# A change to a kernel

A Trainium2 kernel in raw Bass. Each change is traced through the code before it is run; then its result is given, and at the end why.

## The inputs

From the reference program:

~~~python
kernel_name = 'mk_vit_tower_postln_d2_tok_img1024_r4_964632'
~~~

The reference program's inputs, by name, type and shape:

~~~text
x: float32 [4, 512, 256, 4]
L0_tok_W0: float32 [512, 256]
L0_tok_W1: float32 [512, 256]
L0_tok_Wo: float32 [256, 512]
L0_attn_Wq: float32 [256, 256]
L0_attn_bq: float32 [256]
L0_attn_Wk: float32 [256, 256]
L0_attn_bk: float32 [256]
L0_attn_Wv: float32 [256, 256]
L0_attn_bv: float32 [256]
L0_attn_Wo: float32 [256, 256]
L0_attn_bo: float32 [256]
L0_ffn_w_gate: float32 [1024, 256]
L0_ffn_w_up: float32 [1024, 256]
L0_ffn_w_down: float32 [256, 1024]
L1_attn_Wq: float32 [256, 256]
L1_attn_bq: float32 [256]
L1_attn_Wk: float32 [256, 256]
L1_attn_bk: float32 [256]
L1_attn_Wv: float32 [256, 256]
L1_attn_bv: float32 [256]
L1_attn_Wo: float32 [256, 256]
L1_attn_bo: float32 [256]
L1_ffn_wg: float32 [256, 8]
L1_ffn_fc1_w: float32 [8, 1024, 256]
L1_ffn_fc1_b: float32 [8, 1024]
L1_ffn_fc2_w: float32 [8, 1024, 256]
L1_ffn_fc2_b: float32 [8, 256]
L1_ffn_ln_gamma: float32 [256]
L1_ffn_ln_beta: float32 [256]
~~~

## The kernel

This version passes the check below. Parts that the changes do not touch are left out, as marked.

~~~python
from contextlib import ExitStack
import concourse.bass as bass
import numpy as np
from concourse import mybir
F32 = mybir.dt.float32
BF16 = mybir.dt.bfloat16
U32 = mybir.dt.uint32
ALU = mybir.AluOpType
ACT = mybir.ActivationFunctionType
AX = mybir.AxisListType
P = 128
B, S, D = 4, 512, 256
N = B * S
KD = D // P
NT = S // P
NTT = N // P
DE = 512
ME = DE // P
H, DH = 16, 16
SLOT = 32
HG = P // SLOT
NG = H // HG
HB = P // DH
NB = H // HB
Q_PARTS = (0, 0, 1, 0, 2, 1)
K_PARTS = (0, 1, 0, 2, 0, 1)
KS = len(Q_PARTS) * DH
KM = KS + 3
HALF_WINDOW = 64
I0 = 1024
MI = I0 // P
E, HE = 8, 1024
MH = HE // P
CAP = 2 * int(1.25 * ((N + E - 1) // E))
CT = CAP // P
ROWS = E * CAP
HC = CAP // 2
EPS_LN = 1e-5
EPS_Q = 1e-5
EPS_GATE = 1.1920929e-07
MAGIC = 1.5 * 2.0 ** 23
MASKED = -1.0e30
C_ID, C_TRI, C_ONE, C_REV, C_IDX, C_END = 0, 128, 256, 384, 512, 640
M_CAUSAL, M_WINDOW, M_END = 0, S, S + 2 * P
WINDOW, CAUSAL = 0, 1
LAG, TURN = 5, 2
def q_range(kind, kt):
    if kind == CAUSAL:
        return kt * P, S
    return max(0, kt * P - HALF_WINDOW), min(S, (kt + 1) * P + HALF_WINDOW)
def k_range(kind, t):
    if kind == CAUSAL:
        return 0, (t + 1) * P
    return max(0, t * P - HALF_WINDOW), min(S, (t + 1) * P + HALF_WINDOW)
def build(nc, xT, w01, wtok, wattn, wo, battn, brow, wq0, wdn, wgate, consts, masks, w1, w2, b1, b2, lnrow, out):
    disp = nc.dram_tensor("dispatched_rows", (ROWS, D), F32, kind="Internal").ap()
    ydram = nc.dram_tensor("expert_rows", (ROWS + P, D), F32, kind="Internal").ap()
    ctx = ExitStack()
    with ctx:
        def sb(name, shape, dt=F32):
            return ctx.enter_context(nc.sbuf_tensor(name, shape, dt))
        def sem(name):
            return ctx.enter_context(nc.semaphore(name))
        cst = sb("cst", [P, C_END])
# ... lines 65 to 74 left out
        qdn = sb("qdn", [P, MI, D], BF16)
        gatew = sb("gatew", [P, KD, E])
        h3 = sb("h3", [P, NTT, D])
        logits = sb("logits", [P, NTT, E])
        x_sb = sb("x_sb", [P, KD, S])
        h = sb("h", [P, NT, D])
        res = sb("res", [P, NT, D])
        hT = sb("hT", [P, KD, S])
        att = sb("att", [P, NT, D])
        attT = sb("attT", [P, KD, S])
        lnx = att
        stat = sb("stat", [P, 4, 6])
        mv = sb("mv", [P, NTT, 2])
        rstd = sb("rstd", [P, NTT, 2])
        small = sb("small", [P, 32])
        wsc = sb("wsc", [P, 16])
        neg_half = sb("neg_half", [P, 4])
        ident = cst[:, C_ID:C_ID + P]
        ones = cst[:, C_ONE:C_ONE + P]
        ps = ctx.enter_context(nc.psum_tensor("ps", [P, 8, 512], F32))
        def bank(i):
            return ps[:, i, :]
        for_x, for_tok, for_attn, for_ffn, for_cst = (sem(n) for n in (
            "for_x", "for_tok", "for_attn", "for_ffn", "for_cst"))
        prep = sem("prep")
        prep_act = sem("prep_act")
        prep_pe = sem("prep_pe")
        prep_pool = sem("prep_pool")
        zeroed = sem("zeroed")
        routed = sem("routed")
        route_pe = sem("route_pe")
        route_act = sem("route_act")
        dve_route = sem("dve_route")
        scattered = sem("scattered")
        gathered = sem("gathered")
        pos_first = sem("pos_first")
        stored = sem("stored")
        wa_in = sem("wa_in")
        go = [sem(f"go{i}") for i in range(3)]
        arrived = sem("arrived")
        bs = {n: sem(n) for n in (
            "gu_mm", "relu_done", "hid_done", "h0_mm", "h0_done",
            "hT_mm0", "hT_done0", "hT_mm1", "hT_done1", "hT_mm2", "hT_done2",
            "fq_done", "fq_mm", "fqT_done", "fgu_mm", "fsq_done", "fh_done", "fq2_done", "fq2_mm", "fq2T_done",
            "fdn_mm", "lg_mm", "lg_done", "x_in", "keep_done", "dve_chain", "act_chain", "pool_chain")}
        for l in range(2):
            for n in ("qk_mm", "ev_done", "p1_done", "rest_done", "p2_done", "part_done", "stack_in0", "stack_in1",
                      "nmax_in0", "nmax_in1", "nparts_done", "nrow_done", "v_mm", "v_done", "s_mm", "max_done", "nm_mm",
                      "st_mm", "exp_done", "sel_done", "pv_mm", "ot_done", "ob_mm", "o_done", "oT_mm", "oT_done",
                      "pr_mm", "res_done"):
                bs[f"{n}{l}"] = sem(f"{n}{l}")
        for l in range(3):
            for n in ("lns_done", "var_done", "rstd_done", "ln_done"):
                bs[f"{n}{l}"] = sem(f"{n}{l}")
        batch_range = range(arrived.num, max(s.num for s in bs.values()) + 1)
        assert len(batch_range) == len(bs) + 1
        e_arrived = sem("e_arrived")
        es = {n: sem(n) for n in ("wb_in", "xT_mm", "xT_done", "f1_mm", "silu_done", "f2_mm", "y_done", "y_out",
                                  "wa_next")}
        expert_range = range(e_arrived.num, max(s.num for s in es.values()) + 1)
        assert len(expert_range) == len(es) + 1
        c_arrived = sem("c_arrived")
        cs = {n: sem(n) for n in ("mix_done", "hb_done", "n1_done", "pos_done", "cvar_done", "crstd_done", "cn_done", "out_done", "c_chain",
                                  "fin_done")}
        combine_range = range(c_arrived.num, max(s.num for s in cs.values()) + 1)
        assert len(combine_range) == len(cs) + 1
        def turn_ends(eng, gate, turn, counter, clear=None):
            if clear is not None:
                eng.wait_ge(counter, 4)
                eng.sem_clear(clear)
                eng.sem_inc(gate, 1)
            else:
                eng.sem_inc(counter, 1)
                eng.wait_ge(gate, turn + 1)
        with ExitStack() as c2:
            def sb2(name, shape, dt=F32):
                return c2.enter_context(nc.sbuf_tensor(name, shape, dt))
            relu_g = att[:, :, :].rearrange("p (a t) d -> p a (t d)", a=2)
            hid = sb2("hid", [P, ME, S])
            qs = sb2("qs", [P, H, S], BF16)
            ks = sb2("ks", [P, H, S], BF16)
            proj = sb2("proj", [P, 2, S])
            parts = sb2("parts", [P, 2 * NB, 3, S], BF16)
            vaug = sb2("vaug", [P, NT, H * SLOT])
            nmax = sb2("nmax", [P, 2, HG, NT])
            nrest = sb2("nrest", [P, HG, NT])
            nparts = sb2("nparts", [P, 2, NT, 3 * HG], BF16)
            nrows = sb2("nrows", [3 * HG, 2, S], BF16)
            junk = sb2("junk", [P, 2, S], BF16)
            probs = sb2("probs", [P, 3, HG, S])
            oT = sb2("oT", [P, NG, S])
            rsum = sb2("rsum", [P, NT, H])
            fq = sb2("fq", [P, D])
            fqb = sb2("fqb", [P, 2, D], BF16)
            fqT = sb2("fqT", [P, 2, KD, P], BF16)
            fr = hid[:, 0:2, :].rearrange("p a n -> p (a n)")
            fsq = hid[:, 2:4, :].rearrange("p a n -> p (a n)")
            fh = sb2("fh", [P, I0])
            fq2 = sb2("fq2", [P, I0], BF16)
            fq2T = sb2("fq2T", [P, MI, P], BF16)
            zero_rows = h3[:, NTT - 2:NTT, :]
            wgu_f = [v[:, :, :].rearrange("p g s -> p (g s)").bitcast(F32)[:, 0:KD * I0] for v in (qs, ks)]
            wdn_f = oT[:, :, :].rearrange("p g s -> p (g s)")
            with nc.Block() as block:
                @block.sync
                def _(sp):
                    for n in range(2):
                        sp.dma_start(wgu_f[n], wq0[n]).then_inc(for_ffn, 16)
                    sp.dma_start(wdn_f, wdn).then_inc(for_ffn, 16)
                    for k in range(KD):
                        sp.dma_start(tokw[:, k, :], w01[:, k, :]).then_inc(for_tok, 16)
                        sp.dma_start(x_sb[:, k, :], xT[0, k * P:(k + 1) * P, 0:S]).then_inc(for_x, 16)
                    sp.dma_start(tokwo[:, :, :], wtok).then_inc(for_tok, 16)
                    sp.wait_ge(prep_pool, 1)
                    for c in range(ROWS // (2 * P)):
                        sp.dma_start(disp[c * 2 * P:(c + 1) * 2 * P, :].rearrange("(p r) d -> p r d", r=2),
                                     zero_rows).then_inc(zeroed, 16)
                    sp.dma_start(ydram[ROWS:ROWS + P, :], zero_rows[:, 0, :]).then_inc(zeroed, 16)
                    def stack(l):
                        for blk in range(NB):
                            for part, ready in enumerate(("p1_done", "p2_done", "part_done")):
                                for is_k in range(2):
                                    i = 2 * blk + is_k
                                    sp.wait_ge(bs[f"{ready}{l}"], i + 1)
                                    dst, order = (ks, K_PARTS) if is_k else (qs, Q_PARTS)
                                    for r in range(len(order)):
                                        if order[r] == part:
                                            sp.dma_start(dst[r * DH:(r + 1) * DH, blk * HB:(blk + 1) * HB, :],
                                                         parts[:, i, part, :]).then_inc(bs[f"stack_in{blk}{l}"], 16)
                        for g in range(NG):
                            sp.wait_ge(bs[f"nrow_done{l}"], g + 1)
                            sp.dma_start(qs[KS:KM, g * HG:(g + 1) * HG, :], nrows[:, g % 2, :]
                                         ).then_inc(bs[f"nmax_in{g % 2}{l}"], 16)
                    with sp.Fori(0, B) as b:
                        sp.wait_ge(bs["gu_mm"], ME)
                        sp.dma_start(x_sb[:, :, :], xT[0, :, bass.ds((b + 1) % B * S, S)].rearrange(
                            "(k p) n -> p k n", p=P)).then_inc(bs["x_in"], 16)
                        stack(0)
                        stack(1)
                        sp.wait_ge(bs["x_in"], 16)
                        turn_ends(sp, go[0], b, arrived, clear=batch_range)
                @block.gpsimd
                def _(pool):
                    pool.memset(zero_rows[:, :, :], 0.0).then_inc(prep_pool, 1)
                    pool.memset(neg_half[:, :], -0.5)
                    pool.memset(vaug[:, :, :], 0.0).then_inc(prep_pool, 1)
                    pool.wait_ge(prep_pool, 2)
                    pool.memset(vaug[:, :, :].rearrange("p t (h s) -> p (t h) s", s=SLOT)[:, :, DH:DH + 1],
                                1.0).then_inc(prep_pool, 1)
                    def second_parts(l):
                        for i in range(2 * NB):
                            pool.wait_ge(bs[f"rest_done{l}"], i + 1)
                            pool.tensor_copy(parts[:, i, 1, :], proj[:, i % 2, :]).then_inc(bs[f"p2_done{l}"], 1)
                    def residual(l, ready, count):
                        for t in range(NT):
                            if ready is not None:
                                pool.wait_ge(bs[ready], count + t)
                            pool.tensor_tensor(res[:, t, :], h[:, t, :], ar[l][:, D:2 * D],
                                               ALU.add).then_inc(bs[f"res_done{l}"], 1)
                    def select(kind, l):
                        for u in range(NG * NT):
                            kt = u % NT
                            lo, hi = q_range(kind, kt)
                            pool.wait_ge(bs[f"exp_done{l}"], 2 * u + 2)
                            cuts = []
                            if kind == CAUSAL:
                                cuts.append((0, P, 0, 1, -1))
                            else:
                                cut = kt * P + HALF_WINDOW - lo
                                cuts.append((0, cut, lo - kt * P + HALF_WINDOW, 1, -1))
                                cuts.append((cut, hi - lo, 0, -1, 1))
                            for i, (a, z, base, step, mult) in enumerate(cuts):
                                part = probs[:, u % 3, :, a:z]
                                ins = pool.affine_select(out=part, in_=part, compare_op=ALU.is_ge, fill=0.0,
                                                         base=base, pattern=[[0, HG], [step, z - a]],
                                                         channel_multiplier=mult)
                            ins.then_inc(bs[f"sel_done{l}"], 1)
                    def rstds(n, rows):
                        for t in range(rows):
                            pool.wait_ge(bs[f"var_done{n}"], t + 1)
                            pool.tensor_tensor(rstd[:, t, 0:1], mv[:, t, 1:2], neg_half[:, 0:1],
                                               ALU.pow).then_inc(bs[f"rstd_done{n}"], 1)
                    with pool.Fori(0, B) as b:
                        pool.wait_ge(for_attn, 16 * 8)
                        second_parts(0)
                        residual(0, "h0_done", 1)
                        select(WINDOW, 0)
                        rstds(0, NT)
                        rstds(1, NT)
                        second_parts(1)
                        residual(1, "ln_done1", 1)
                        select(CAUSAL, 1)
                        rstds(2, NT)
                        pool.wait_ge(zeroed, 16 * (ROWS // (2 * P) + 1))
                        for t in range(NT):
                            pool.wait_ge(bs["ln_done2"], t + 1)
                            pool.tensor_copy(h3[:, bass.ds(b * NT + t, 1), :], h[:, t:t + 1, :]
                                             ).then_inc(bs["keep_done"], 1)
                        pool.wait_ge(bs["keep_done"], NT)
                        turn_ends(pool, go[0], b, arrived)
                @block.scalar
                def _(act):
                    act.dma_start(cst[:, :], consts).then_inc(for_cst, 16)
                    act.dma_start(fh[:, 0:M_END], masks).then_inc(for_cst, 16)
                    for l in range(2):
                        act.dma_start(aw[l][:, :, :], wattn[l]).then_inc(for_attn, 16)
                        act.dma_start(awo[l][:, :, :], wo[l]).then_inc(for_attn, 16)
                        act.dma_start(ab[l][:, :], battn[l]).then_inc(for_attn, 16)
                        act.dma_start(ar[l][:, :], brow[l]).then_inc(for_attn, 16)
                    act.dma_start(gatew[:, :, :], wgate).then_inc(for_cst, 16)
                    def turned(n, l):
                        for t in range(NT):
                            act.wait_ge(bs[f"hT_mm{n}"], t + 1)
                            act.activation(hT[:, :, t * P:(t + 1) * P],
                                           bank(6 + t % 2)[:, 0:KD * P].rearrange("p (k n) -> p k n", k=KD),
                                           ACT.Copy).then_inc(bs[f"hT_done{n}"], 1)
                    def attention(kind, l):
                        for i in range(2 * NB):
                            act.wait_ge(bs[f"qk_mm{l}"], i + 1)
                            if i >= 2:
                                act.wait_ge(bs[f"part_done{l}"], i - 1)
                            kw = dict(bias=ab[l][:, i:i + 1], scale=1.0 if i % 2 else DH ** -0.5)
                            act.activation(proj[:, i % 2, :], bank(i % 4), ACT.Identity,
                                           **kw).then_inc(bs[f"ev_done{l}"], 1)
                            act.activation(parts[:, i, 0, :], bank(i % 4), ACT.Identity,
                                           **kw).then_inc(bs[f"p1_done{l}"], 1)
                        def maxima_rows(g):
                            act.wait_ge(bs[f"nm_mm{l}"], g + 1)
                            if g >= 2:
                                act.wait_ge(bs[f"nmax_in{g % 2}{l}"], 16 * (g // 2))
                            act.activation(nrows[:, g % 2, :], bank(7).bitcast(BF16)[0:3 * HG, 0:S],
                                           ACT.Copy).then_inc(bs[f"nrow_done{l}"], 1)
                        for u in range(NG * NT):
                            g, kt = divmod(u, NT)
                            lo, hi = q_range(kind, kt)
                            if u == 0:
                                maxima_rows(0)
                            if u >= 3:
                                act.wait_ge(bs[f"pv_mm{l}"], u - 2)
                            for half in range(2):
                                v = 2 * u + half
                                pair = 2 * (1 - half)
                                if (v + LAG - TURN) % (2 * NT) == 0 and v < 2 * NT * (NG - 1):
                                    maxima_rows((v + LAG - TURN) // (2 * NT))
                                act.wait_ge(bs[f"st_mm{l}"], v + 1)
                                act.activation(probs[:, u % 3, pair:pair + 2, 0:hi - lo],
                                               ps[:, 2 * (v % 2):2 * (v % 2) + 2, 0:hi - lo],
                                               ACT.Exp).then_inc(bs[f"exp_done{l}"], 1)
                            if kt == 1 and g:
                                act.wait_ge(bs[f"pv_mm{l}"], NT * g)
                                act.activation(oT[:, g - 1, :], bank(6), ACT.Copy).then_inc(bs[f"ot_done{l}"], 1)
                        act.wait_ge(bs[f"pv_mm{l}"], NT * NG)
                        act.activation(oT[:, NG - 1, :], bank(6), ACT.Copy).then_inc(bs[f"ot_done{l}"], 1)
                        for t in range(NT):
                            act.wait_ge(bs[f"oT_mm{l}"], t + 1)
                            act.activation(attT[:, :, t * P:(t + 1) * P],
                                           bank(6 + t % 2)[:, 0:KD * P].rearrange("p (k n) -> p k n", k=KD),
                                           ACT.Copy).then_inc(bs[f"oT_done{l}"], 1)
                    with act.Fori(0, B) as b:
                        for m in range(ME):
                            act.wait_ge(bs["gu_mm"], m + 1)
                            if m >= 2:
                                act.wait_ge(bs["hid_done"], m - 1)
                            act.activation(relu_g[:, m % 2, :], bank(2 * (m % 2)),
                                           ACT.Relu).then_inc(bs["relu_done"], 1)
                        turned(0, 0)
                        act.wait_ge(for_attn, 16 * 8)
                        attention(WINDOW, 0)
                        def gate_squares(t):
                            act.wait_ge(bs["fq_mm"], t + 1)
                            if t >= 2:
                                act.wait_ge(bs["fgu_mm"], t - 1)
                            act.activation(fqT[:, t % 2, :, :],
                                           bank(6 + t % 2).bitcast(BF16)[:, 0:KD * P].rearrange(
                                               "p (k n) -> p k n", k=KD), ACT.Copy).then_inc(bs["fqT_done"], 1)
                            act.wait_ge(bs["fgu_mm"], t + 1)
                            act.activation(hid[:, 0:2, :], ps[:, 0:2, :],
                                           ACT.Relu).then_inc(bs["act_chain"], 1)
                            act.wait_ge(bs["act_chain"], t + 1)
                            if t:
                                act.wait_ge(bs["fh_done"], t)
                            act.activation(fsq, fr, ACT.Square).then_inc(bs["fsq_done"], 1)
                        gate_squares(0)
                        for t in range(NT):
                            if t + 1 < NT:
                                gate_squares(t + 1)
                            act.wait_ge(bs["fq2_mm"], t + 1)
                            if t:
                                act.wait_ge(bs["fdn_mm"], t)
# ... lines 364 to 372 left out
                def _(pe):
# ... lines 374 to 384 left out
                    def attention(kind, l, hT_ready):
# ... lines 386 to 405 left out
                        def scores(g, t, pair):
# ... lines 407 to 410 left out
                            for j in (pair, pair + 1):
# ... lines 412 to 414 left out
                                hd = g * HG + j
                                mm(bank(4 + j % 2)[:, 0:hi - lo], qs[0:KS, hd, t * P:(t + 1) * P],
                                   ks[0:KS, hd, lo:hi], start=True, stop=True).then_inc(bs[f"s_mm{l}"], 1)
                        def maxima(g):
                            pe.wait_ge(bs[f"nparts_done{l}"], g + 1)
# ... lines 420 to 425 left out
                        def scores_T(g, kt, half):
# ... lines 427 to 434 left out
                            for i in range(2):
                                j = pair + i
                                hd = g * HG + j
                                ins = mm(bank(2 * (v % 2) + i)[:, 0:hi - lo], ks[0:KM, hd, kt * P:(kt + 1) * P],
                                         qs[0:KM, hd, lo:hi], start=True, stop=True)
                            ins.then_inc(bs[f"st_mm{l}"], 1)
                        def values(g, kt):
# ... lines 442 to 479 left out
                        def heads_turn(t):
                            pe.wait_ge(bs[f"o_done{l}"], t + 1)
                            if t >= 2:
                                pe.wait_ge(bs[f"oT_done{l}"], t - 1)
                            for k in range(KD):
                                ins = pe.transpose(bank(6 + t % 2)[:, k * P:(k + 1) * P],
                                                   att[:, t, k * P:(k + 1) * P], ident)
                            ins.then_inc(bs[f"oT_mm{l}"], 1)
                        def project(t):
                            pe.wait_ge(bs[f"oT_done{l}"], t + 1)
                            if t >= 2:
                                pe.wait_ge(bs[f"lns_done{2 * l}"], t - 1)
                            for k in range(KD):
                                ins = mm(bank(t % 2)[:, 0:D], attT[:, k, t * P:(t + 1) * P], awo[l][:, k, :],
                                         start=(k == 0), stop=(k == KD - 1))
                            ins.then_inc(bs[f"pr_mm{l}"], 1)
                        for s in range(NT + 2):
                            if s < NT:
                                heads_back(s)
                            if 1 <= s < NT + 1:
                                heads_turn(s - 1)
                            if s >= 2:
                                project(s - 2)
                    pe.wait_ge(prep, 1)
                    mm(bank(7)[:, 0:4], ones, wsc[:, 0:4], start=True, stop=True).then_inc(prep_pe, 1)
                    pe.wait_ge(for_x, 16 * 2)
                    pe.wait_ge(for_tok, 16 * 3)
                    pe.wait_ge(for_cst, 16 * 3)
                    pe.wait_ge(prep_pool, 3)
                    pe.wait_ge(prep, 2)
                    with pe.Fori(0, B) as b:
                        for m in range(ME):
                            if m >= 2:
                                pe.wait_ge(bs["hid_done"], m - 1)
                            for n in range(2):
                                c = n * DE + m * P
                                for k in range(KD):
                                    ins = mm(bank(2 * (m % 2) + n), tokw[:, k, c:c + P], x_sb[:, k, :],
                                             start=(k == 0), stop=(k == KD - 1))
                            ins.then_inc(bs["gu_mm"], 1)
                        turn0 = turn(0, "h0_done")
                        pe.wait_ge(bs["hid_done"], ME)
                        for t in range(NT + 1):
                            if t < NT:
                                if t >= 2:
                                    pe.wait_ge(bs["h0_done"], t - 1)
                                for m in range(ME):
                                    ins = mm(bank(4 + t % 2)[:, 0:D], hid[:, m, t * P:(t + 1) * P], tokwo[:, m, :],
                                             start=(m == 0), stop=(m == ME - 1))
                                ins.then_inc(bs["h0_mm"], 1)
                            if t:
                                turn0(t - 1)
                        pe.wait_ge(for_attn, 16 * 8)
                        attention(WINDOW, 0, "hT_done0")
                        def f_turn(t):
                            pe.wait_ge(bs["fq_done"], t + 1)
                            if t >= 2:
                                pe.wait_ge(bs["fqT_done"], t - 1)
                            for k in range(KD):
                                ins = pe.transpose(bank(6 + t % 2).bitcast(BF16)[:, k * P:(k + 1) * P],
                                                   fqb[:, t % 2, k * P:(k + 1) * P], identb[:, :])
                            ins.then_inc(bs["fq_mm"], 1)
                        def f_up(t):
                            pe.wait_ge(bs["fqT_done"], t + 1)
                            if t:
                                pe.wait_ge(bs["fh_done"], t)
                            else:
                                pe.wait_ge(bs["lns_done0"], NT)
                            for n in range(4):
                                for k in range(KD):
                                    ins = mm(bank(n), fqT[:, t % 2, k, :], qgu[:, k, n * 512:(n + 1) * 512],
                                             start=(k == 0), stop=(k == KD - 1))
                            ins.then_inc(bs["fgu_mm"], 1)
                        def f_turn2(t):
                            pe.wait_ge(bs["fq2_done"], t + 1)
# ... lines 555 to 576 left out
                            f_down(t)
                        for t in range(NT):
                            turn1(t)
                        attention(CAUSAL, 1, "hT_done1")
                        turn2 = turn(2, "ln_done2")
                        for t in range(NT):
                            turn2(t)
                        pe.wait_ge(bs["hT_done2"], NT)
                        for t in range(NT):
                            for k in range(KD):
                                ins = mm(bank(4)[:, t * E:(t + 1) * E], hT[:, k, t * P:(t + 1) * P], gatew[:, k, :],
                                         start=(k == 0), stop=(k == KD - 1))
                        ins.then_inc(bs["lg_mm"], 1)
                        pe.wait_ge(bs["lg_mm"], 1)
                        turn_ends(pe, go[0], b, arrived)
                @block.vector
                def _(dve):
                    done = [0]
                    def link(ins):
                        done[0] += 1
                        ins.then_inc(bs["dve_chain"], 1)
                        dve.wait_ge(bs["dve_chain"], done[0])
                    dve.wait_ge(for_ffn, 16 * 3)
                    dve.wait_ge(for_cst, 48)
                    dve.wait_ge(prep_pool, 3)
                    link(dve.memset(wsc[:, :], 0.0))
                    ws = (wgu_f[0], wgu_f[1], wdn_f)
                    for n, w in enumerate(ws):
                        ins = dve.tensor_reduce(wsc[:, n:n + 1], w, AX.X, ALU.add, apply_absolute_value=True)
                    ins.then_inc(prep, 1)
                    dve.tensor_copy(identb[:, :], ident)
                    dve.tensor_copy(maskb[:, :], fh[:, 0:M_END])
                    dve.tensor_copy(trib[:, :], cst[:, C_TRI:C_TRI + 2 * P])
                    dve.wait_ge(prep_pe, 1)
                    link(dve.tensor_scalar(wsc[:, 4:8], bank(7)[:, 0:4], 1.0 / (I0 * D), EPS_Q, ALU.mult, ALU.max))
                    link(dve.reciprocal(wsc[:, 8:12], wsc[:, 4:8]))
                    for n, w in enumerate(ws):
                        q = qgu[:, :, n * I0:(n + 1) * I0] if n < 2 else qdn[:, :, :]
                        link(dve.tensor_scalar(w, w, wsc[:, 8 + n:9 + n], MAGIC, ALU.mult, ALU.add))
                        link(dve.tensor_scalar(w, w, MAGIC + 1.0, MAGIC - 1.0, ALU.min, ALU.max))
                        link(dve.tensor_scalar(q, w.rearrange("p (k n) -> p k n", k=q.shape[1]), MAGIC, None,
                                               ALU.subtract))
                    link(dve.tensor_tensor(wsc[:, 12:13], wsc[:, 4:5], wsc[:, 4:5], ALU.mult))
                    link(dve.tensor_tensor(wsc[:, 12:13], wsc[:, 12:13], wsc[:, 5:6], ALU.mult))
                    link(dve.tensor_scalar(wsc[:, 13:14], wsc[:, 6:7], 1.0 / 127.0, None, ALU.mult))
                    dve.wait_ge(for_attn, 16 * 8)
                    for l in range(2):
                        ab_q = ab[l][:, :].rearrange("p (b c) -> p b c", c=2)[:, :, 0:1]
                        link(dve.tensor_scalar(ab_q, ab_q, DH ** -0.5, None, ALU.mult))
                    link(dve.memset(ks[KS:KM, :, :], 1.0))
                    dve.nop().then_inc(prep, 1)
                    dve.sem_clear(bs["dve_chain"])
                    done[0] = 0
                    def ln_sum(n, t, psum, res_in, scale=None):
                        o = lnx[:, t, :]
                        if scale is None:
                            ins = dve.tensor_tensor(o, psum, res_in, ALU.add)
                        else:
                            ins = dve.scalar_tensor_tensor(o, psum, scale, res_in, ALU.mult, ALU.add)
                        ins.then_inc(bs[f"lns_done{n}"], 1)
                        dve.wait_ge(bs[f"lns_done{n}"], t + 1)
                        link(dve.bn_stats(stat[:, t % 2, :], o))
                        link(dve.bn_aggr(mv[:, t, :], stat[:, t % 2, :]))
                        dve.tensor_scalar(mv[:, t, 1:2], mv[:, t, 1:2], EPS_LN, None,
                                          ALU.add).then_inc(bs[f"var_done{n}"], 1)
                    def ln_out(n, t):
                        dve.wait_ge(bs[f"rstd_done{n}"], t + 1)
                        dve.tensor_scalar(h[:, t, :], lnx[:, t, :], mv[:, t, 0:1], rstd[:, t, 0:1], ALU.subtract,
                                          ALU.mult).then_inc(bs[f"ln_done{n}"], 1)
                    def attention(kind, l):
                        def remainders(blk):
                            for i in range(2 * blk, 2 * blk + 2):
# ... lines 649 to 706 left out
                    def quant(t):
                        c = small[:, 8 * (t % 4):8 * (t % 4) + 8]
                        dve.wait_ge(bs["ln_done0"], t + 1)
                        link(dve.tensor_reduce(c[:, 0:1], h[:, t, :], AX.X, ALU.max, apply_absolute_value=True))
                        link(dve.tensor_scalar(c[:, 0:1], c[:, 0:1], EPS_Q, 1.0 / 127.0, ALU.max, ALU.mult))
                        link(dve.reciprocal(c[:, 1:2], c[:, 0:1]))
                        link(dve.tensor_scalar(fq[:, :], h[:, t, :], c[:, 1:2], MAGIC, ALU.mult, ALU.add))
                        if t >= 2:
                            dve.wait_ge(bs["fq_mm"], t - 1)
                        dve.tensor_scalar(fqb[:, t % 2, :], fq[:, :], MAGIC, 127.0, ALU.subtract,
                                          ALU.min).then_inc(bs["fq_done"], 1)
                        link(dve.tensor_tensor(c[:, 2:3], c[:, 0:1], c[:, 0:1], ALU.mult))
                        link(dve.tensor_tensor(c[:, 2:3], c[:, 2:3], c[:, 0:1], ALU.mult))
                        link(dve.tensor_tensor(c[:, 2:3], c[:, 2:3], wsc[:, 12:13], ALU.mult))
# ... lines 721 to 725 left out
                                          ALU.mult).then_inc(bs["fh_done"], 1)
                        dve.wait_ge(bs["fh_done"], t + 1)
                        link(dve.tensor_reduce(c[:, 3:4], fh[:, :], AX.X, ALU.max, apply_absolute_value=True))
                        link(dve.tensor_tensor(c[:, 3:4], c[:, 3:4], c[:, 2:3], ALU.mult))
                        link(dve.tensor_scalar(c[:, 3:4], c[:, 3:4], EPS_Q, None, ALU.max))
                        link(dve.reciprocal(c[:, 4:5], c[:, 3:4]))
                        link(dve.tensor_tensor(c[:, 4:5], c[:, 4:5], c[:, 2:3], ALU.mult))
                        link(dve.tensor_scalar(c[:, 4:5], c[:, 4:5], 127.0, None, ALU.mult))
                        link(dve.tensor_tensor(c[:, 5:6], c[:, 3:4], wsc[:, 13:14], ALU.mult))
                        link(dve.tensor_scalar(fh[:, :], fh[:, :], c[:, 4:5], MAGIC, ALU.mult, ALU.add))
                        if t:
                            dve.wait_ge(bs["fq2_mm"], t)
                        dve.tensor_scalar(fq2[:, :], fh[:, :], MAGIC, 127.0, ALU.subtract,
                                          ALU.min).then_inc(bs["fq2_done"], 1)
                    with dve.Fori(0, B) as b:
                        for m in range(ME):
                            dve.wait_ge(bs["relu_done"], m + 1)
                            dve.tensor_tensor(hid[:, m, :], bank(2 * (m % 2) + 1), relu_g[:, m % 2, :],
                                              ALU.mult).then_inc(bs["hid_done"], 1)
                        for t in range(NT):
                            dve.wait_ge(bs["h0_mm"], t + 1)
                            dve.tensor_copy(h[:, t, :], bank(4 + t % 2)[:, 0:D]).then_inc(bs["h0_done"], 1)
                        dve.wait_ge(for_attn, 16 * 8)
                        attention(WINDOW, 0)
                        quant(0)
                        quant(1)
                        hidden(0)
                        for t in range(NT):
                            if t + 2 < NT:
                                quant(t + 2)
                            if t + 1 < NT:
                                hidden(t + 1)
                            dve.wait_ge(bs["fdn_mm"], t + 1)
                            ln_sum(1, t, bank(5)[:, 0:D], h[:, t, :], scale=small[:, 8 * t + 5:8 * t + 6])
                            ln_out(1, t)
                        attention(CAUSAL, 1)
                        dve.wait_ge(bs["lg_mm"], 1)
                        dve.tensor_copy(logits[:, bass.ds(b * NT, NT), :],
                                        bank(4)[:, 0:NT * E].rearrange("p (t e) -> p t e", e=E)
                                        ).then_inc(bs["lg_done"], 1)
                        dve.wait_ge(bs["lg_done"], 1)
                        turn_ends(dve, go[0], b, arrived)
                        done[0] = 0
        with ExitStack() as c3:
            def sb3(name, shape, dt=F32):
                return c3.enter_context(nc.sbuf_tensor(name, shape, dt))
            R = {n: sb3(f"r_{n}", [P, NTT, E]) for n in ("e", "p", "q", "m0", "m1", "t0")}
# ... lines 773 to 794 left out
            with nc.Block() as block:
                def load_weights(eng, e, s, sem_):
                    eng.dma_start(w1s[:, s, :, :], w1[bass.ds(e, 1), :, :, :].rearrange("o p k n -> p (o k) n")
                                  ).then_inc(sem_, 16)
                    eng.dma_start(w2s[:, s, :, :], w2[bass.ds(e, 1), :, :, :].rearrange("o p k n -> p (o k) n")
                                  ).then_inc(sem_, 16)
                    eng.dma_start(b2s[:, s, :], b2[bass.ds(e, 1), :, :].rearrange("o p n -> p (o n)")
                                  ).then_inc(sem_, 16)
                def load_rows(eng, e, s, sem_):
                    eng.dma_start(dx[:, s, :, :], dx_v[bass.ds(e, 1), :, :, :].rearrange("o p t d -> p (o t) d")
                                  ).then_inc(sem_, 16)
                @block.sync
                def _(sp):
                    sp.dma_start(b1s[:, :, :], b1).then_inc(wa_in, 16)
                    sp.dma_start(lnr[:, :], lnrow).then_inc(wa_in, 16)
                    load_weights(sp, 0, 0, wa_in)
                    sp.wait_ge(scattered, 16 * 2 * NTT)
                    load_rows(sp, 0, 0, wa_in)
                    with sp.Fori(0, E // 2) as i:
                        load_weights(sp, i * 2 + 1, 1, es["wb_in"])
                        load_rows(sp, i * 2 + 1, 1, es["wb_in"])
                        nxt = (i * 2 + 2) % E
                        sp.wait_ge(es["f2_mm"], CT)
                        sp.wait_ge(es["y_done"], CT)
                        load_weights(sp, nxt, 0, es["wa_next"])
                        load_rows(sp, nxt, 0, es["wa_next"])
                        for j in range(2):
                            sp.wait_ge(es["y_done"], CT * (j + 1))
                            sp.dma_start(y_v[bass.ds(i * 2 + j, 1), :, :, :].rearrange("o p t d -> p (o t) d"),
                                         ysb[:, :, :]).then_inc(es["y_out"], 16)
                        sp.wait_ge(es["y_out"], 32)
                        sp.wait_ge(es["wa_next"], 64)
                        turn_ends(sp, go[1], i, e_arrived, clear=expert_range)
                @block.gpsimd
                def _(pool):
                    pool.wait_ge(routed, 1)
                    for t in range(NTT):
                        for k in range(2):
                            pool.indirect_dma_start(
                                out=disp, out_offset=bass.IndirectOffsetOnAxis(ap=posu[:, k, t:t + 1], axis=0),
                                in_=h3[:, t, :], in_offset=None, bounds_check=ROWS - 1,
                                oob_is_err=False).then_inc(scattered, 16)
                    with pool.Fori(0, E // 2) as i:
                        turn_ends(pool, go[1], i, e_arrived)
# ... lines 839 to 887 left out
                def _(act):
                    act.wait_ge(route_act, 1)
                    act.activation(R["e"][:, :, :], R["t0"][:, :, :], ACT.Exp).then_inc(route_act, 1)
                    act.wait_ge(wa_in, 16 * 6)
                    with act.Fori(0, E // 2) as i:
                        for s in range(2):
                            for m in range(MH):
                                n = s * MH + m
                                act.wait_ge(es["f1_mm"], n + 1)
                                if m == 0 and s:
                                    act.wait_ge(es["f2_mm"], CT)
                                act.activation(hTe[:, m, :].rearrange("p (a n) -> p a n", a=2),
                                               ps[:, 2 * (n % 2):2 * (n % 2) + 2, 0:HC], ACT.Silu,
                                               bias=b1s[:, bass.ds(i * 2 + s, 1), m:m + 1].rearrange(
                                                   "p a b -> p (a b)")).then_inc(es["silu_done"], 1)
                        act.wait_ge(es["silu_done"], 2 * MH)
                        turn_ends(act, go[1], i, e_arrived)
                @block.vector
                def _(dve):
                    done = [0]
                    def link(ins):
                        done[0] += 1
                        ins.then_inc(dve_route, 1)
                        dve.wait_ge(dve_route, done[0])
                    def bc(v):
                        return v.rearrange("p (t o) -> p t o", o=1).to_broadcast([P, NTT, E])
# ... lines 914 to 923 left out
                    for k in range(2):
# ... lines 925 to 934 left out
                        if k == 0:
                            link(dve.tensor_scalar(R["t0"][:, :, :], m[:, :, :], -4.0, None, ALU.mult))
                            link(dve.tensor_tensor(R["q"][:, :, :], cur[:, :, :], R["t0"][:, :, :], ALU.add))
                            cur = R["q"]
                    dve.nop().then_inc(route_pe, 1)
                    link(dve.tensor_tensor(rc[:, 5, :], rc[:, 3, :], rc[:, 4, :], ALU.add))
                    link(dve.tensor_scalar(rc[:, 5, :], rc[:, 5, :], EPS_GATE, None, ALU.max))
# ... lines 942 to 1007 left out
                def _(sp):
                    with sp.Fori(0, B) as b:
                        sp.wait_ge(cs["fin_done"], NT)
                        sp.dma_start(outv[bass.ds(b, 1), :, :, :].rearrange("o p t d -> p (o t) d"),
                                     n2).then_inc(cs["out_done"], 16)
                        sp.wait_ge(cs["out_done"], 16)
                        turn_ends(sp, go[2], b, c_arrived, clear=combine_range)
                @block.gpsimd
                def _(pool):
                    def gather(t):
                        for k in range(2):
                            pool.indirect_dma_start(
                                out=y_at[k][:, t, :], out_offset=None, in_=ydram,
                                in_offset=bass.IndirectOffsetOnAxis(ap=pos_turn[:, k, t:t + 1], axis=0)
                            ).then_inc(gathered, 16)
                    pool.tensor_copy(pos_turn[:, :, :], posu[:, :, 0:NT]).then_inc(pos_first, 1)
                    pool.wait_ge(pos_first, 1)
                    for t in range(NT):
                        gather(t)
                    with pool.Fori(0, B) as b:
                        pool.wait_ge(gathered, (b + 1) * (16 * 2 * NT))
                        pool.tensor_copy(pos_turn[:, :, :], posu[:, :, bass.ds((b + 1) % B * NT, NT)]
                                         ).then_inc(cs["pos_done"], 1)
                        for t in range(NT):
                            pool.tensor_tensor(hb[:, t:t + 1, :], h3[:, bass.ds(b * NT + t, 1), :],
                                               lnr[:, D:2 * D].rearrange("p (o d) -> p o d", o=1),
                                               ALU.add).then_inc(cs["hb_done"], 1)
                        for t in range(2 * NT):
                            if t < NT:
                                if t == 0:
                                    pool.wait_ge(cs["pos_done"], 1)
                                pool.wait_ge(cs["mix_done"], NT + t + 1)
                                gather(t)
                            pool.wait_ge(cs["cvar_done"], t + 1)
                            pool.tensor_tensor(rstd[:, t, 0:1], mv[:, t, 1:2], neg_half[:, 0:1],
                                               ALU.pow).then_inc(cs["crstd_done"], 1)
                        pool.wait_ge(cs["crstd_done"], 2 * NT)
                        turn_ends(pool, go[2], b, c_arrived)
                    pool.wait_ge(gathered, 16 * 2 * (NTT + NT))
                @block.scalar
                def _(act):
                    with act.Fori(0, B) as b:
                        turn_ends(act, go[2], b, c_arrived)
                @block.tensor
                def _(pe):
                    with pe.Fori(0, B) as b:
                        turn_ends(pe, go[2], b, c_arrived)
# ... lines 1055 to 1057 left out
                    def link(ins):
                        done[0] += 1
                        ins.then_inc(cs["c_chain"], 1)
                        dve.wait_ge(cs["c_chain"], done[0])
                    def moments(n, x):
                        link(dve.bn_stats(stat[:, n % 2, :], x))
                        link(dve.bn_aggr(mv[:, n, :], stat[:, n % 2, :]))
                        dve.tensor_scalar(mv[:, n, 1:2], mv[:, n, 1:2], EPS_LN, None,
                                          ALU.add).then_inc(cs["cvar_done"], 1)
                    with dve.Fori(0, B) as b:
                        def tile(v, t):
                            return v[:, bass.ds(b * NT + t, 1), :].rearrange("p o d -> p (o d)")
# ... lines 1070 to 1098 left out
def kernel(**inputs):
# ... lines 1100 to 1102 left out
    def rows(w):
        return w.reshape(-1, P, w.shape[1]).transpose(1, 0, 2)
    def wide(*vs):
        return np.broadcast_to(np.concatenate(vs)[None], (P, sum(v.size for v in vs)))
    def by_dim(w):
        return w.reshape(-1, NB, HB, DH).swapaxes(2, 3).reshape(w.shape)
# ... lines 1109 to 1128 left out
    ins = {
# ... lines 1130 to 1132 left out
        "wattn": np.stack(wattn), "wo": np.stack(wo), "battn": np.stack(battn), "brow": np.stack(brow),
        "wq0": np.stack([rows(a["L0_ffn_w_gate"].T).reshape(P, -1), rows(a["L0_ffn_w_up"].T).reshape(P, -1)]),
        "wdn": rows(a["L0_ffn_w_down"].T).reshape(P, -1),
        "wgate": rows(a["L1_ffn_wg"]),
        "consts": consts, "masks": masks,
        "w1": a["L1_ffn_fc1_w"].transpose(0, 2, 1).reshape(E, KD, P, HE).transpose(0, 2, 1, 3),
# ... lines 1139 to 1145 left out
    aps = [nc.dram_tensor(n, v.shape, mybir.dt.from_np(v.dtype), kind="ExternalInput").ap() for n, v in ins.items()]
    out = nc.dram_tensor("out", (B, S, D), F32, kind="ExternalOutput").ap()
# ... lines 1148 to 1150 left out
~~~

## The check

Each version is built for the chip and then run in the instruction-level simulator with its race detector on. The run must end, and the outputs must be finite and agree with the reference within bounds. A version can fail by a data race, a semaphore race, a deadlock, NaN or inf, wrong values, a read of memory that it has not written, or a refusal by the build. The simulator fills memory that was never written with NaN and refuses most reads of bytes that still belong to an earlier tile. The race detector takes semaphore waits and drains, with what follows from them, as order. Queue order serves between TensorE's matmuls and transposes, except in the row-tile case below; on another engine it does not order a compute instruction's write after an earlier compute instruction's read, whatever the distance. It also counts as data races, when nothing orders them, two engines on one PSUM bank and 32-partition quadrant, reads included; two matmuls from different row tiles of one tiling mode into one bank and quadrant; and two Pool instructions in which different Q7 cores both read or both write the same 16 partitions, the cores being counted from each operand's start partition. A wait on an engine's compute instruction covers its earlier compute instructions. Most reads of SBUF or PSUM bytes last written under another tensor's name are refused, padding included.

## Change 1, to the kernel above

~~~diff
--- before.py
+++ after.py
@@ -94,8 +94,9 @@
         ps = ctx.enter_context(nc.psum_tensor("ps", [P, 8, 512], F32))
         def bank(i):
             return ps[:, i, :]
-        for_x, for_tok, for_attn, for_ffn, for_cst = (sem(n) for n in (
-            "for_x", "for_tok", "for_attn", "for_ffn", "for_cst"))
+        for_x, for_tok, for_attn, for_cst = (sem(n) for n in ("for_x", "for_tok", "for_attn", "for_cst"))
+        for_ffn = [sem(f"for_ffn_{n}") for n in ("gate", "up", "down")]
+        keys_read = sem("keys_read")
         prep = sem("prep")
         prep_act = sem("prep_act")
         prep_pe = sem("prep_pe")
@@ -179,13 +180,14 @@
                 @block.sync
                 def _(sp):
                     for n in range(2):
-                        sp.dma_start(wgu_f[n], wq0[n]).then_inc(for_ffn, 16)
-                    sp.dma_start(wdn_f, wdn).then_inc(for_ffn, 16)
+                        sp.dma_start(wgu_f[n], wq0[n]).then_inc(for_ffn[n], 16)
+                    sp.dma_start(wdn_f, wdn).then_inc(for_ffn[2], 16)
                     for k in range(KD):
                         sp.dma_start(tokw[:, k, :], w01[:, k, :]).then_inc(for_tok, 16)
                         sp.dma_start(x_sb[:, k, :], xT[0, k * P:(k + 1) * P, 0:S]).then_inc(for_x, 16)
                     sp.dma_start(tokwo[:, :, :], wtok).then_inc(for_tok, 16)
                     sp.wait_ge(prep_pool, 1)
+                    sp.wait_ge(for_attn, 16 * 9)
                     for c in range(ROWS // (2 * P)):
                         sp.dma_start(disp[c * 2 * P:(c + 1) * 2 * P, :].rearrange("(p r) d -> p r d", r=2),
                                      zero_rows).then_inc(zeroed, 16)
@@ -221,6 +223,9 @@
                     pool.wait_ge(prep_pool, 2)
                     pool.memset(vaug[:, :, :].rearrange("p t (h s) -> p (t h) s", s=SLOT)[:, :, DH:DH + 1],
                                 1.0).then_inc(prep_pool, 1)
+                    pool.wait_ge(prep_pool, 3)
+                    pool.wait_ge(keys_read, 1)
+                    pool.memset(ks[KS:KM, :, :], 1.0).then_inc(prep_pool, 1)
                     def second_parts(l):
                         for i in range(2 * NB):
                             pool.wait_ge(bs[f"rest_done{l}"], i + 1)
@@ -255,7 +260,7 @@
                             pool.tensor_tensor(rstd[:, t, 0:1], mv[:, t, 1:2], neg_half[:, 0:1],
                                                ALU.pow).then_inc(bs[f"rstd_done{n}"], 1)
                     with pool.Fori(0, B) as b:
-                        pool.wait_ge(for_attn, 16 * 8)
+                        pool.wait_ge(for_attn, 16 * 9)
                         second_parts(0)
                         residual(0, "h0_done", 1)
                         select(WINDOW, 0)
@@ -276,12 +281,14 @@
                 def _(act):
                     act.dma_start(cst[:, :], consts).then_inc(for_cst, 16)
                     act.dma_start(fh[:, 0:M_END], masks).then_inc(for_cst, 16)
+                    for n in range(3):
+                        act.wait_ge(for_ffn[n], 16)
                     for l in range(2):
                         act.dma_start(aw[l][:, :, :], wattn[l]).then_inc(for_attn, 16)
                         act.dma_start(awo[l][:, :, :], wo[l]).then_inc(for_attn, 16)
                         act.dma_start(ab[l][:, :], battn[l]).then_inc(for_attn, 16)
                         act.dma_start(ar[l][:, :], brow[l]).then_inc(for_attn, 16)
-                    act.dma_start(gatew[:, :, :], wgate).then_inc(for_cst, 16)
+                    act.dma_start(gatew[:, :, :], wgate).then_inc(for_attn, 16)
                     def turned(n, l):
                         for t in range(NT):
                             act.wait_ge(bs[f"hT_mm{n}"], t + 1)
@@ -338,7 +345,7 @@
                             act.activation(relu_g[:, m % 2, :], bank(2 * (m % 2)),
                                            ACT.Relu).then_inc(bs["relu_done"], 1)
                         turned(0, 0)
-                        act.wait_ge(for_attn, 16 * 8)
+                        act.wait_ge(for_attn, 16 * 9)
                         attention(WINDOW, 0)
                         def gate_squares(t):
                             act.wait_ge(bs["fq_mm"], t + 1)
@@ -500,12 +507,12 @@
                                 heads_turn(s - 1)
                             if s >= 2:
                                 project(s - 2)
+                    pe.wait_ge(for_cst, 16 * 2)
                     pe.wait_ge(prep, 1)
                     mm(bank(7)[:, 0:4], ones, wsc[:, 0:4], start=True, stop=True).then_inc(prep_pe, 1)
                     pe.wait_ge(for_x, 16 * 2)
                     pe.wait_ge(for_tok, 16 * 3)
-                    pe.wait_ge(for_cst, 16 * 3)
-                    pe.wait_ge(prep_pool, 3)
+                    pe.wait_ge(prep_pool, 4)
                     pe.wait_ge(prep, 2)
                     with pe.Fori(0, B) as b:
                         for m in range(ME):
@@ -529,7 +536,7 @@
                                 ins.then_inc(bs["h0_mm"], 1)
                             if t:
                                 turn0(t - 1)
-                        pe.wait_ge(for_attn, 16 * 8)
+                        pe.wait_ge(for_attn, 16 * 9)
                         attention(WINDOW, 0, "hT_done0")
                         def f_turn(t):
                             pe.wait_ge(bs["fq_done"], t + 1)
@@ -596,34 +603,35 @@
                         done[0] += 1
                         ins.then_inc(bs["dve_chain"], 1)
                         dve.wait_ge(bs["dve_chain"], done[0])
-                    dve.wait_ge(for_ffn, 16 * 3)
-                    dve.wait_ge(for_cst, 48)
-                    dve.wait_ge(prep_pool, 3)
                     link(dve.memset(wsc[:, :], 0.0))
                     ws = (wgu_f[0], wgu_f[1], wdn_f)
                     for n, w in enumerate(ws):
+                        dve.wait_ge(for_ffn[n], 16)
                         ins = dve.tensor_reduce(wsc[:, n:n + 1], w, AX.X, ALU.add, apply_absolute_value=True)
                     ins.then_inc(prep, 1)
+                    dve.wait_ge(for_cst, 16 * 2)
                     dve.tensor_copy(identb[:, :], ident)
                     dve.tensor_copy(maskb[:, :], fh[:, 0:M_END])
                     dve.tensor_copy(trib[:, :], cst[:, C_TRI:C_TRI + 2 * P])
                     dve.wait_ge(prep_pe, 1)
                     link(dve.tensor_scalar(wsc[:, 4:8], bank(7)[:, 0:4], 1.0 / (I0 * D), EPS_Q, ALU.mult, ALU.max))
                     link(dve.reciprocal(wsc[:, 8:12], wsc[:, 4:8]))
-                    for n, w in enumerate(ws):
+                    for n in (1, 0, 2):
+                        w = ws[n]
                         q = qgu[:, :, n * I0:(n + 1) * I0] if n < 2 else qdn[:, :, :]
                         link(dve.tensor_scalar(w, w, wsc[:, 8 + n:9 + n], MAGIC, ALU.mult, ALU.add))
                         link(dve.tensor_scalar(w, w, MAGIC + 1.0, MAGIC - 1.0, ALU.min, ALU.max))
                         link(dve.tensor_scalar(q, w.rearrange("p (k n) -> p k n", k=q.shape[1]), MAGIC, None,
                                                ALU.subtract))
+                        if n == 1:
+                            dve.nop().then_inc(keys_read, 1)
                     link(dve.tensor_tensor(wsc[:, 12:13], wsc[:, 4:5], wsc[:, 4:5], ALU.mult))
                     link(dve.tensor_tensor(wsc[:, 12:13], wsc[:, 12:13], wsc[:, 5:6], ALU.mult))
                     link(dve.tensor_scalar(wsc[:, 13:14], wsc[:, 6:7], 1.0 / 127.0, None, ALU.mult))
-                    dve.wait_ge(for_attn, 16 * 8)
+                    dve.wait_ge(for_attn, 16 * 9)
                     for l in range(2):
                         ab_q = ab[l][:, :].rearrange("p (b c) -> p b c", c=2)[:, :, 0:1]
                         link(dve.tensor_scalar(ab_q, ab_q, DH ** -0.5, None, ALU.mult))
-                    link(dve.memset(ks[KS:KM, :, :], 1.0))
                     dve.nop().then_inc(prep, 1)
                     dve.sem_clear(bs["dve_chain"])
                     done[0] = 0
@@ -745,7 +753,7 @@
                         for t in range(NT):
                             dve.wait_ge(bs["h0_mm"], t + 1)
                             dve.tensor_copy(h[:, t, :], bank(4 + t % 2)[:, 0:D]).then_inc(bs["h0_done"], 1)
-                        dve.wait_ge(for_attn, 16 * 8)
+                        dve.wait_ge(for_attn, 16 * 9)
                         attention(WINDOW, 0)
                         quant(0)
                         quant(1)
~~~

### Trace

1. Hunks in order.
   - Semaphores: `for_ffn` becomes a list of three; `keys_read` is new.
   - sync: each weight DMA increments its own `for_ffn[n]`; `sp.wait_ge(for_attn, 16 * 9)` is added before the `disp` zeroing.
   - gpsimd: waits on `prep_pool` 3 and `keys_read` 1, then `memset(ks[KS:KM, :, :], 1.0)` with a fourth `prep_pool`; loop wait 8 to 9.
   - scalar: three `for_ffn` waits before the attention loads; the `gatew` load now increments `for_attn`; loop wait 8 to 9.
   - tensor: `for_cst` 32 moved before the `ones` matmul; `prep_pool` 3 to 4; `for_attn` 9.
   - vector: the opening waits go; `for_ffn[n]` per reduce; `for_cst` 32 before the copies; quantising order (1, 0, 2); a `nop` increments `keys_read`; the `ks` memset goes; `for_attn` 9 twice.

2. Semaphore names and totals. `for_ffn[0]`, `[1]` and `[2]` get one DMA each, so 16 is the full count. The Trainium skill warns that two DMAs in flight sharing one semaphore can pass an intermediate count early; per-weight semaphores avoid that. `for_cst` now gets `cst` and `masks`: 32, and both printed waits are 32. `for_attn` gets 2 x 4 + 1 = 9 DMAs: 144. Printed waits sit in sync, gpsimd, scalar, tensor and vector (twice), all `16 * 9`. No 128 remains that another mix of DMAs could meet. The semaphore count rises by three, from about 140 to about 143. The new ones precede `arrived`, so the contiguous ranges `batch_range`, `expert_range` and `combine_range` merely shift.

3. Can the start-up cycle? Sync issues its weight loads with no wait, so all `for_ffn` reach 16. Scalar then issues nine loads and `for_attn` reaches 144. Vector needs `for_ffn` and gives `prep` = 1. Tensor needs `for_cst` 32 and `prep` 1 and gives `prep_pe`. Vector then quantises n = 1 and gives `keys_read`. Gpsimd needs its own `prep_pool` 3 and `keys_read`, then gives `prep_pool` 4. Tensor needs `prep_pool` 4 and `prep` 2; vector gives `prep` 2 after `for_attn`. Vector no longer waits on `prep_pool`, so no edge runs back from gpsimd to vector. Sync's new wait needs scalar only, and scalar never waits for `zeroed` in the printed lines. Every wait has a producer.

4. The `ks` memset against the weight view. `wgu_f[1]` is the first 2048 fp32 of `ks`, all 128 partitions. Writers: the DMA, then `tensor_scalar(w, w, ...)` twice; last reader: `link(dve.tensor_scalar(q, w.rearrange(...), MAGIC, None, ALU.subtract))`. Is `dve.nop().then_inc(keys_read, 1)` enough, given that the Trainium skill says a trailing nop's increment is no completion signal? Here `link` makes vector wait `dve_chain` >= `done[0]` before the nop, and that increment is attached to the subtract itself. So the nop fires only after the read of `w` completes, and gpsimd's write follows it. The nop in the n = 1 branch runs first in (1, 0, 2); n = 0 and 2 work on `qs` and `oT`, other tensors.

5. Does a reordered n change results? `q` is `qgu[:, :, 1024:2048]` for n = 1, then `0:1024`, then `qdn`; scales are `wsc[:, 8 + n]`, indexed by n. `ws[n]` keeps the pairing. Values are the same.

6. Consumers of `ks[96:99]`: KS = 6 x 16 = 96, KM = 99. `scores_T` reads `ks[0:KM, ...]` on tensor, which waited `prep_pool` 4 before its loop. The stacking DMAs write `dst[r * DH:(r + 1) * DH]`, partitions 0 to 95, disjoint from the memset, and follow `p1_done`, which follows `qk_mm`. All 16 heads are filled, with the value 1.0 as before. The operand is SBUF, BF16, three partitions from 96: ordinary for a Pool memset.

7. Q7 core overlap: the new memset starts at partition 96 with cores counted from there, while `vaug` and `zero_rows` memsets count from 0. Could they be unordered neighbours? Before it stands `pool.wait_ge(prep_pool, 3)`, which covers all four earlier memsets, `neg_half` included. After it comes `second_parts(0)`, a 128-partition copy behind `rest_done0` >= 1. The emission of `rest_done` is in the omitted `remainders`; its upstream `p1_done` comes from scalar after `qk_mm`, and tensor reaches its loop only with `prep_pool` 4. Even before that, vector's loop starts from `relu_done`, which needs `gu_mm`. Any increment of `rest_done0` from vector's attention thus follows the memset's completion.

8. Removed vector wait `prep_pool` 3: it ordered vector after the writes of `h3`, `neg_half` and `vaug`. Vector's preamble touches `wsc`, `cst`, `fh`, `bank(7)`, `identb`, `maskb`, `trib`, `qgu`, `qdn`, the weight views and `ab`; none overlap. In the loop vector begins at `relu_done` >= 1, behind tensor's `prep_pool` 4, so later `vaug` accesses stay ordered.

9. `wsc`: `link(dve.memset(wsc...))` needs no load and completes before the reduces, which write columns 0, 1, 2. The third reduce increments `prep`; a wait on it covers the first two. Tensor reads columns 0:4, column 3 being the memset zero. Its `ones` operand lies in `cst`; formerly ordered through vector, now by tensor's own `for_cst` 32. Vector reads `ident`, `fh` and `C_TRI` after its own `for_cst` 32.

10. `gatew`: first printed read is the logits matmul, after tensor's `for_attn` 144. The routing consumers of `cst` in later blocks come after the first block ends.

11. `prep` 2 no longer covers a `ks` memset, but still follows `link` on both `ab_q` scalings, and the preceding `dve_chain` wait covers `identb`, `maskb` and `trib`. `dve.sem_clear(bs["dve_chain"])` follows a satisfied wait for the last count, with no increment outstanding. `prep_pool` waits: 1 by sync, 2 and 3 by gpsimd, 4 by tensor; increments come from one engine in fixed order.

12. Sync's added wait only delays the `disp` zeroing and what sync issues behind it; `zero_rows` is next written by gpsimd after the full `zeroed` count. The `zeroed` total, ROWS / 256 + 1 DMAs, is unaltered.

13. Weighing: no fault was found in the printed lines. The riskiest new access is gpsimd's write of `ks[96:99]` over the bytes vector reads as weights; `link` before the nop, `pool.wait_ge(keys_read, 1)`, and `pe.wait_ge(prep_pool, 4)` close both sides. The forecast is a pass, with a small remainder for omitted lines.

Verdict before the run: it passes the check (chance of passing: 92 in 100).

### Result

The version passed the check.

## Why change 1 passed

A near version failed with a data race:

~~~text
RaceCondition: Single-core race (core 0)
READ(cst) without proper synchronization with prior op WRITE(cst) that updates for_cst to 16, but this READ only waited on for_cst >= 0. The prior op is SDMA packets on HWDGE queue of Activation (qActDynamicHW) engines 0,1,2,3,4,5,6,7,8,9,10,11,12,13,14,15 (#0 on engine 0).
Prior Instruction I-393 : ACT DMACopy out=[dt.float32@cst_set:[[640, 128], [1, 640]]] in=[dt.float32@consts_set:[[640, 128], [1, 640]]] queue=qActDynamicHW mode=Copy oob_is_err=True cce_op=AluOpType.bypass single_packet=False ant_dge_precooked=True  update:S[for_cst]+=16
[cut]
~~~

From that version to this one:

~~~diff
--- before.py
+++ after.py
@@ -224,4 +224,5 @@
                     pool.memset(vaug[:, :, :].rearrange("p t (h s) -> p (t h) s", s=SLOT)[:, :, DH:DH + 1],
                                 1.0).then_inc(prep_pool, 1)
+                    pool.wait_ge(prep_pool, 3)
                     pool.wait_ge(keys_read, 1)
                     pool.memset(ks[KS:KM, :, :], 1.0).then_inc(prep_pool, 1)
@@ -507,9 +508,9 @@
                             if s >= 2:
                                 project(s - 2)
+                    pe.wait_ge(for_cst, 16 * 2)
                     pe.wait_ge(prep, 1)
                     mm(bank(7)[:, 0:4], ones, wsc[:, 0:4], start=True, stop=True).then_inc(prep_pe, 1)
                     pe.wait_ge(for_x, 16 * 2)
                     pe.wait_ge(for_tok, 16 * 3)
-                    pe.wait_ge(for_cst, 16 * 2)
                     pe.wait_ge(prep_pool, 4)
                     pe.wait_ge(prep, 2)
~~~

The place most easily broken is the tensor queue's first matmul, `mm(bank(7)[:, 0:4], ones, wsc[:, 0:4], ...)`. Its operand `ones` is a slice of `cst`, which the scalar queue's DMA fills under `for_cst`. Before the change, vector waited `for_cst` 48 ahead of its reduces, so tensor's `prep` wait carried the load's completion. The change moves vector's `for_cst` wait behind the reduce that increments `prep`, so `prep` 1 no longer says anything about `cst`. The line that restores the order is `pe.wait_ge(for_cst, 16 * 2)`, now ahead of the matmul.

The near version has that wait after the matmul, and its message reports a READ of `cst` that "only waited on for_cst >= 0" against the Activation DMA writing `cst`. The reader's instruction is cut from the message; it is the `ones` matmul, the only instruction reading `cst` that the hunk moves that wait across.

The rule comes from the message and the Trainium skill: a DMA's data has landed only once its semaphore's full increment has arrived. Two loads share `for_cst`, and 32 is their total, so no partial mix meets it.

The near version also lacks `pool.wait_ge(prep_pool, 3)`; the printed message does not concern it, and what its absence alone does is not run.

On a chip. No chip run of this version is shown, and a pass in the simulator leaves that open.

The trace in hindsight. The forecast was right. Step 9 decided it: "`ones` operand lies in `cst`; formerly ordered through vector, now by tensor's own `for_cst` 32". Step 13 ranks the `ks[96:99]` memset as riskiest, while the run shown failed on `cst`; the `ks` closure in step 4 is still sound, because `link` waits for the subtract before the nop. Recounted: 9 loads give `for_attn` 144, two give `for_cst` 32, and KS is 96, KM 99. Step 7 leaned on the left-out `remainders`, steps 2 and 10 on printed lines only. The pass settles these doubts for the simulator.

To carry over. When a change moves or removes a wait on one engine, list the other engines that got that DMA's completion through its semaphore, and check each is still ordered after the DMA's full count before its first read, by its own wait or through an engine that waited for that count before it signalled.
